# Rebalancing the sparse tail: a ninth degree group, ScalarE slots in the tail units, earlier tile-0 steps, and the overflow-flag reduction on other PSUM banks

A Trainium2 kernel in raw Bass, reviewed for correctness before it was run.

## The reference

~~~python
import numpy as np
import jax
import jax.numpy as jnp
def _softmax(x, axis=-1):
    return jax.nn.softmax(x, axis=axis)
def _gelu(x):
    return jax.nn.gelu(x, approximate=True)
def _silu(x):
    return jax.nn.silu(x)
def _sigmoid(x):
    return jax.nn.sigmoid(x)
def _layernorm(x, axis=-1, eps=1e-5):
    m = jnp.mean(x, axis=axis, keepdims=True)
    v = jnp.var(x, axis=axis, keepdims=True)
    return (x - m) / jnp.sqrt(v + eps)
def _scatter_add(tgt, idx, src, axis=0):
    return tgt.at[idx].add(src)
def _segment_sum(src, seg, n):
    return jax.ops.segment_sum(src, seg, n)
kernel_name = 'mk_adj_preln_d1_adj_256_b18c82'
def setup_inputs(seed: int = 0):
    np.random.seed(seed)
    _w = jnp.asarray
    def _rec_inputs():
        import jax
        import jax.numpy as jnp
        _gk = jax.random.key(seed)
        x = -0.000929 + 1 * jax.random.normal(jax.random.fold_in(_gk, 1), (8192, 256), jnp.float32)
        _w = (1.0 + jnp.arange(8192, dtype=jnp.float32)) ** -0.5
        _w = _w / _w.mean()
        _pij = jnp.clip(0.00195312 * _w[:, None] * _w[None, :], 0.0, 1.0)
        _a = jax.random.uniform(jax.random.fold_in(_gk, 2), (8192, 8192)) < _pij
        _a = jnp.logical_or(_a, jnp.eye(8192, dtype=bool))
        _af = _a.astype(jnp.float32)
        _af = _af * jax.random.uniform(jax.random.fold_in(_gk, 3), (8192, 8192), jnp.float32, 0.05, 1)
        adj = _af
        return x, adj
    x, adj = _rec_inputs()
    def _L0_gnn_setup():
        import jax, jax.numpy as jnp
        import numpy as np
        N = 4096
        IN = 256
        H = 8
        D = 32
        ALPHA = 0.2
        key = jax.random.key(seed)
        ks = jax.random.split(key, 9)
        xav = lambda k, sh: jax.random.normal(k, sh, jnp.float32) * np.float32(np.sqrt(2.0 / (sh[0] + sh[-1])))
        return {'x': jax.random.normal(ks[0], (N, IN), jnp.float32), 'adj_matrix': jax.random.uniform(ks[1], (N, N), jnp.float32), 'W': xav(ks[2], (H * D, IN)), 'We': xav(ks[3], (H, 1)), 'be': jnp.zeros((H,), jnp.float32), 'a_src': xav(ks[4], (H, D)), 'a_dst': xav(ks[5], (H, D)), 'Wr': xav(ks[6], (H * D, IN)), 'br': jnp.zeros((H * D,), jnp.float32)}
    _L0_gnn_all = _L0_gnn_setup()
    _L0_gnn_in = {k: v for k, v in _L0_gnn_all.items() if k in ('W', 'We', 'be', 'a_src', 'a_dst', 'Wr', 'br', )}
    del _L0_gnn_all
    return {
        "x": x,
        "adj": adj,
        "L0_gnn_W": _L0_gnn_in["W"],
        "L0_gnn_We": _L0_gnn_in["We"],
        "L0_gnn_be": _L0_gnn_in["be"],
        "L0_gnn_a_src": _L0_gnn_in["a_src"],
        "L0_gnn_a_dst": _L0_gnn_in["a_dst"],
        "L0_gnn_Wr": _L0_gnn_in["Wr"],
        "L0_gnn_br": _L0_gnn_in["br"],
    }
def reference(x, adj, L0_gnn_W, L0_gnn_We, L0_gnn_be, L0_gnn_a_src, L0_gnn_a_dst, L0_gnn_Wr, L0_gnn_br):
    import jax
    import jax.numpy as jnp
    def _L0_gnn_ref(x, adj_matrix, W, We, be, a_src, a_dst, Wr, br):
        import jax, jax.numpy as jnp
        import numpy as np
        N = 4096
        IN = 256
        H = 8
        D = 32
        ALPHA = 0.2
        n = x.shape[0]
        h = (x @ W.T).reshape(n, H, D)
        s_src = jnp.einsum('nhd,hd->nh', h, a_src)
        s_dst = jnp.einsum('nhd,hd->nh', h, a_dst)
        attn = s_src[:, None, :] + s_dst[None, :, :]
        attn = attn + adj_matrix[:, :, None] * We[:, 0] + be
        mask = (adj_matrix > 0)[:, :, None]
        attn = jnp.where(mask, attn, -jnp.inf)
        attn = jax.nn.leaky_relu(attn, ALPHA)
        attn = jax.nn.softmax(attn, axis=1)
        h_out = jnp.einsum('ijh,jhd->ihd', attn, h).reshape(n, H * D)
        return h_out + x @ Wr.T + br
    h = jnp.maximum(_layernorm(x, axis=-1), 0.0)
    x = x + _L0_gnn_ref(h, adj, L0_gnn_W, L0_gnn_We, L0_gnn_be, L0_gnn_a_src, L0_gnn_a_dst, L0_gnn_Wr, L0_gnn_br)
    return x
_drawn_inputs = setup_inputs
def setup_inputs(seed=0):
    import zlib
    import numpy as np
    out = dict(_drawn_inputs(seed))
    spreads = {'L0_gnn_be': (0.0, 2.0), 'L0_gnn_br': (0.0, 0.1)}
    factors = {'L0_gnn_We': 2.95, 'L0_gnn_a_src': 2.996}
    for name, (base, spread) in spreads.items():
        noise = np.random.default_rng([zlib.crc32(name.encode()), seed]).standard_normal(out[name].shape)
        drawn = base * np.exp(spread * noise) if base else spread * noise
        out[name] = jnp.asarray(drawn.astype(out[name].dtype))
    for name, factor in factors.items():
        out[name] = (out[name] * factor).astype(out[name].dtype)
    return out
~~~

## The kernel before

This version passed the check below.

Parts that the change does not touch are left out, as marked.

~~~python
from contextlib import ExitStack
import numpy as np
import concourse.bass as bass
from concourse import mybir
ALU = mybir.AluOpType
ACT = mybir.ActivationFunctionType
F32 = mybir.dt.float32
U32 = mybir.dt.uint32
I32 = mybir.dt.int32
BF16 = mybir.dt.bfloat16
AX_X = mybir.AxisListType.X
P = 128
N = 8192
IN = 256
H = 8
D = 32
HD = H * D
TILES = N // P
UNITS = TILES // 2
ROW = HD + H
ALPHA = 0.2
EPS = 1e-5
NEG = -1e30
PAD = 8
JBITS = 17
LOW = (1 << JBITS) - 1
GSLOTS = 81
LANES = 4
PIECES = 8
PIECE = N // PIECES
FIRST = 1
HEAD = 9
GROUPS = ((4, (50, 32, 28, 24)),
          (8, (36, 26, 24, 22, 20, 18, 17, 15)),
          (16, (29, 20, 18, 16, 15, 14, 13, 11)),
          (24, (25, 17, 15, 14, 13, 12, 11, 9)),
          (32, (22, 15, 14, 13, 12, 11, 10, 8)),
          (40, (23, 15, 13, 12, 10, 9, 8, 7)),
          (48, (23, 13, 12, 11, 10, 9, 8, 7)),
          (56, (20, 13, 11, 10, 9, 8, 7, 6)))
DIRECT = (75, 61, 58)
SEGS = {1: (35, 2.3), 2: (26, 2.0), 3: (19, 2.0), 4: (17, 1.9), 8: (14, 2.1), 14: (12, 1.8), 16: (9, 2.0), 24: (9, 2.1), 32: (7, 2.0),
        48: (7, 1.6)}
FOUND = (5, 7, 10, 12, 15, 16, 18, 20, 21, 22)
LEAD = 13
GMAX = max(len(ks) for _, ks in GROUPS)
KLIST = max(ks[0] for _, ks in GROUPS)
KMAX = 8 * (max(DIRECT) // 8 + 1)
VMAX = 8 * max(n for n, _ in SEGS.values())
WIDE = max(len(ks) * (HEAD + 2 * ks[0]) for _, ks in GROUPS)
RANKS = max(len(ks) * (ks[0] + 1) for _, ks in GROUPS)
OUTS = 4
LATE = 3
RES_FIRST = 13
GROUP = 8
HALF = N // 2
QUARTER = N // 4
STEPS = 4 * H
DST_BUFS = 3
TAIL = 51
SMALL_FROM = 50
SMALL = (GSLOTS * ROW - N // 2 - DST_BUFS * QUARTER - 4 * 512) // ROW
MASKED = -2.0 ** 100
PACE = 9.0
ASIDE_HEAD = 5
HOOKED = 6
class Source:
    def __init__(self, t, K, group, place):
        self.t, self.K, self.group, self.place = t, K, group, place
        self.segs, self.power = SEGS[max(a for a in SEGS if a <= t)]
        self.rounds = K // 8 + 1
class Unit:
    def __init__(self, u, K, source, group, place):
        self.u, self.K, self.source, self.group, self.place = u, K, source, group, place
        self.act_slots = 0 if u >= TAIL else K // 2 if K < 18 else 10 if K < 20 or K > 38 else 14 if K < 32 else 16
        self.ring_slots = SMALL if u >= SMALL_FROM else GSLOTS
        self.parts = 2 if K < 30 else 3 if K < 40 else 8
    def dve_parts(self):
        n = self.K - self.act_slots
        cuts = [n * i // self.parts for i in range(self.parts + 1)]
        return list(zip(cuts[:-1], cuts[1:]))
    def slots(self, lo, hi):
        at, n = (self.ring + lo) % self.ring_slots, hi - lo
        first = min(n, self.ring_slots - at)
        return [(lo, at, first)] + ([(lo + first, 0, n - first)] if n > first else [])
    def slot(self, k):
        return self.slots(k, k + 1)[0][1]
class Group:
    def __init__(self, g, t0, ks):
        self.g, self.t0, self.ks, self.n, self.K = g, t0, ks, len(ks), ks[0]
        self.W, self.D = HEAD + 2 * ks[0], ks[0] + 1
        self.first = t0 - FIRST
        self.listed = t0 + self.n - FIRST
def plan():
    sources = [Source(FIRST + i, K, None, None) for i, K in enumerate(DIRECT)]
    units = [Unit(i, K, sources[i], None, None) for i, K in enumerate(DIRECT)]
    groups = []
    for g, (t0, ks) in enumerate(GROUPS):
        group = Group(g, t0, ks)
        groups.append(group)
        for i, K in enumerate(ks):
            sources.append(Source(t0 + i, group.K, group, i))
            units.append(Unit(len(units), K, None, group, i))
    found = [FOUND[u] if u < len(FOUND) else min(len(sources), u + LEAD) for u in range(len(units))]
    for group in groups:
        group.ranked_at = min(u for u in range(len(units)) if found[u] >= group.listed)
        group.placed_at = min(group.ranked_at + 1, group.first - 2)
        group.at_once = group.placed_at == group.ranked_at
        group.dealt_after = min(max(group.placed_at + 1, group.first - 3), group.first - 1)
        group.loaded_after = min(group.dealt_after + 1, group.first - 1)
    at, owner, part_sums, acts, issued = 0, [None] * GSLOTS, 0, 0, 0
    for un in units:
        if un.u == SMALL_FROM:
            at = 0
        un.ring = at
        un.free_at = [owner[un.slot(k)] for k in range(un.K)]
        un.parts_before, un.act_before = part_sums, acts
        for n, (lo, hi) in enumerate(un.dve_parts()):
            for k in range(lo, hi):
                owner[un.slot(k)] = ("part_sum", part_sums + n + 1)
        for k in range(un.K - un.act_slots, un.K):
            owner[un.slot(k)] = ("tile_sum", un.u + 1)
        part_sums += un.parts
        acts += un.act_slots
        at = (at + un.K) % un.ring_slots
        un.gather_seq = issued
        issued += un.K
        if un.u >= LATE:
            units[un.u - LATE].store_seq = issued
            issued += 1
        for group in groups:
            if group.dealt_after == un.u:
                group.deal_seq = issued
                issued += group.n
            if group.loaded_after == un.u:
                group.load_seq = issued
                issued += 1
    for un in units[-LATE:]:
        un.store_seq = issued
        issued += 1
    passed, taken = 0.0, 0
    for un in units:
        passed += 1.35 * (un.K + 1) if un.u >= TAIL else 0.0
        un.steps = range(taken, min(STEPS, int(passed / PACE)))
        taken = max(taken, un.steps.stop)
    assert taken <= 4 * ASIDE_HEAD
    return sources, units, groups, found, taken
def segments(n, power):
    bounds = [0]
    for s in range(1, n + 1):
        bounds.append(max(bounds[-1] + 8, int(round(N * (s / n) ** power))))
    return bounds
def gat_kernel(nc, x, adj, W, We, be, a_src, a_dst, Wr, br, out):
    table = nc.dram_tensor("table", (N + PAD, ROW), F32, kind="Internal").ap()
    resid = nc.dram_tensor("resid", (N, HD), F32, kind="Internal").ap()
    dst_rows = nc.dram_tensor("dst_rows", (H, N), F32, kind="Internal").ap()
    normed = nc.dram_tensor("normed", (UNITS, P, 2 * IN), F32, kind="Internal").ap()
    with ExitStack() as ctx:
        sources, units, groups, found, steps_taken = plan()
        lists = [nc.dram_tensor(f"lists{group.g}", (group.n * P, group.W), F32, kind="Internal").ap() for group in groups]
        def sb(name, shape, dt=F32):
            return ctx.enter_context(nc.sbuf_tensor(name, shape, dt))
        def sem(name):
            return ctx.enter_context(nc.semaphore(name))
        banks = ctx.enter_context(nc.psum_tensor("banks", [P, 8, 512], F32))
        ps_hnT = banks[:, 0:2, :].rearrange("p u (b n) -> p u b n", b=2)
        ps_hd = banks[:, 2:6, 0:ROW + H].rearrange("p (u b) n -> p u b n", u=2)
        ps_res = banks[:, 4:6, 0:HD]
        ps_dst = banks[:, 6, :]
        ps_w, ps_w2 = banks[:, 6, :], banks[:, 7, :]
        ps_sum = banks[:, 0:2, 0:HD]
        ps_pt = [banks[:, q, :] for q in (2, 3, 6, 7)]
        ps_acc = banks[0:D, 4:6, 0:P]
        ps_out = banks[:, 4:6, 256:256 + D]
        ps_rank, ps_above = banks[:, 2, :], banks[:, 3, :]
        ps_flag, ps_flag_row = banks[:, 4, 384:512], banks[:, 5, 384:512]
        ident = sb("ident", [P, P])
        ones = sb("ones", [P, P])
        w_all = sb("w_all", [P, 2, 528])
        eps = sb("eps", [P, 1])
        br_all = sb("br_all", [P, HD])
        be_all = sb("be_all", [P, H])
        we_all = sb("we_all", [P, H])
        seg_base = {(n, w): sb(f"seg_base{n}_{int(10 * w)}", [P, n * 8]) for n, w in sorted({(so.segs, so.power) for so in sources})}
        s_all = sb("s_all", [P, TILES, H])
        flags = sb("flags", [P, TILES])
        flagT = sb("flagT", [TILES, 1])
        flag_row = sb("flag_row", [1, TILES], I32)
        group_row = sb("group_row", [1, TILES // GROUP], I32)
        any_row = sb("any_row", [1, 1], I32)
        adj_sb = sb("adj_sb", [P, 2, N])
        arena = sb("arena", [P, max(GSLOTS * ROW + 4 * WIDE + 2 * IN, 3 * N)])
        gath = arena[:, 0:GSLOTS * ROW].rearrange("p (k r) -> p k r", r=ROW)
        stage, dealt = (arena[:, GSLOTS * ROW + i * 2 * WIDE:GSLOTS * ROW + (i + 1) * 2 * WIDE].rearrange(
            "p (b w) -> p b w", b=2) for i in range(2))
        work = sb("work", [P, max(5 * VMAX + 4 * KMAX, 2 * TILES * D)])
        val8, idx8, jpad, key_lo, key_hi = (work[:, i * VMAX:(i + 1) * VMAX] for i in range(5))
        idx8, jpad, key_lo, key_hi = (w.bitcast(U32) for w in (idx8, jpad, key_lo, key_hi))
        slot_lo, slot_hi = (work[:, 5 * VMAX + i * KMAX:5 * VMAX + (i + 1) * KMAX].bitcast(U32) for i in range(2))
        ahi = sb("ahi", [P, KMAX], U32)
        own = [sb(f"own{i}", [P, HEAD + 2 * K]) for i, K in enumerate(DIRECT)]
        ids = sb("ids", [P, TILES], U32)
        left = [5 * VMAX + 2 * KMAX]
        def spare(width):
            left[0] += width
            assert left[0] <= 2 * TILES * D
            return work[:, left[0] - width:left[0]]
        numbers = spare(KLIST + 1)
        limits = spare(len(GROUPS) * (KLIST + 1)).rearrange("p (g d) -> p g d", d=KLIST + 1)
        valid = spare(GMAX * KLIST)
        degree = sb("degree", [P, GMAX])
        same = spare(RANKS)
        above = spare(RANKS)
        above_sum = sb("above_sum", [P, KLIST + 1])
        excess = sb("excess", [P, KLIST + 1])
        over = sb("over", [P, 1])
# ... lines 217 to 227 left out
        def sums_of(u):
            return out_sb[u % OUTS if u < TAIL or u % OUTS < 2 else 2 + u % OUTS]
        hx_two = sb("hx_two", [P, 2, 2 * IN])
        lists_end = GSLOTS * ROW + 4 * WIDE
# ... lines 232 to 274 left out
        first_a = adj_sb[:, 1, :]
        first_u = [arena[:, 0:N] if h in (ASIDE_HEAD, ASIDE_HEAD + 2) else adj_sb[:, 0, :] for h in range(H)]
        assert SMALL * ROW >= N
        def own_on_vector(h, r):
            return r % 2 == 1 or h >= ASIDE_HEAD
        def turned_before(h):
            if h == ASIDE_HEAD:
                return None
            return h - 2 if h > ASIDE_HEAD else h - 1
        first_res, first_out = prob[:, 0, 20 * H:20 * H + HD], prob[:, 1, 20 * H:20 * H + HD]
        first_max, first_top, first_leak, first_nmax, first_den, first_rec = (
            own[0][:, lo:hi] for lo, hi in ((0, 4), (4, 6), (6, 8), (8, 10), (10, 12), (12, 14)))
        first_sum = own[0][:, 16:24].rearrange("p (b r) -> p b r", b=2)
        S = {n: sem(n) for n in (
# ... lines 289 to 299 left out
            "landed0", "landed1", "landed2", "landed3", "z1", "z2", "z3", "z_ready", "exped", "summed_p", "recip",
            "weighted", "part_sum", "tile_sum", "evac",
            "fl_t", "fl_max", "fl_row", "fl_ready", "gr_ready", "act_weighted", "flag_init",
            "d_adj", "d_free", "d_mask", "d_ot", "d_oT", "d_dst0", "d_dst1", "d_w", "d_h0", "d_h1", "d_acc", "d_u1", "d_m1", "d_m2", "d_m", "d_leak", "d_own", "d_src", "d_exp",
# ... lines 304 to 333 left out
        def listed(eng, un):
            if un.group is None:
                eng.wait_ge(S["decoded"], un.u + 1)
            else:
                landed(eng, un.group.load_seq + 1)
        segs_before = [sum(so.segs for so in sources[:c]) for c in range(len(sources))]
        def scans_of(so, n):
            return sum(lo < (n + 1) * PIECE for lo in segments(so.segs, so.power)[:-1])
# ... lines 342 to 345 left out
        def _(sp):
# ... lines 347 to 375 left out
            with sp.Fori(3, UNITS // 4) as i:
                for q in range(4):
                    load_rows(4 * i + q, q)
            for c in range(1, len(sources)):
                for n in range(PIECES):
                    load_piece(c, n)
# ... lines 382 to 388 left out
            sp.dma_start(first_res, resid[0:P, :]).then_inc(S["t_res"], 16)
            for i in range(STEPS):
                h, r = divmod(i, 4)
                if i >= DST_BUFS:
# ... lines 393 to 419 left out
        def _(pool):
# ... lines 421 to 437 left out
            for group in groups:
                room = [P * sum(K > d for K in group.ks) for d in range(group.D)]
                edges = [d for d in range(group.D) if d == 0 or room[d] != room[d - 1]] + [group.D]
                for lo, hi in zip(edges[:-1], edges[1:]):
                    last = pool.memset(limits[:, group.g, lo:hi], float(room[lo]))
# ... lines 443 to 491 left out
            def store(un):
                pool.wait_ge(S["evac"], un.u + 1)
                if un.place in (None, 0):
                    rows = un.group.t0 + un.group.n if un.group else un.source.t + 1
                    for b in range(3):
                        if rows > b:
# ... lines 498 to 536 left out
        def _(dve):
# ... lines 538 to 545 left out
            def normalize(u, q):
                i = u // 4 if isinstance(u, int) else u >> 2
                dve.wait_ge(S[f"x_in{q}"], 16 * i + 16)
                for b in range(2):
# ... lines 550 to 557 left out
                dve.wait_ge(S["rstd_done"], u + 1)
                if not isinstance(u, int) or u >= 2:
                    dve.wait_ge(S["hnT_ps"], u - 1)
                for b in range(2):
# ... lines 562 to 564 left out
            def add_biases(u, q):
# ... lines 566 to 570 left out
                dve.sem_inc(S["x_free"], 1)
            sorted_before = [2 * sum(so.rounds for so in sources[:c]) for c in range(len(sources))]
            def scan(c, s):
                so = sources[c]
# ... lines 575 to 586 left out
            def keys(c):
                so = sources[c]
                VN = 8 * so.segs
# ... lines 590 to 609 left out
            def sort_step(c, m):
# ... lines 611 to 619 left out
                elif q < so.rounds - 1:
                    v.match_replace(kl, sl, kl, 0.0)
                    v.match_replace(kh, sh, kh, 0.0).then_inc(S["sorted_"], 1)
                else:
                    v.tensor_scalar(ahi[:, 0:so.K], slot_hi[:, 0:so.K], JBITS, 0x7FFFFFFF, ALU.logical_shift_left,
                                    ALU.bitwise_and).then_inc(S["sorted_"], 1)
# ... lines 626 to 732 left out
            def weight(un):
                dve.wait_ge(S["exped"], un.u + 1)
                for lo, hi in un.dve_parts():
# ... lines 736 to 739 left out
                    last.then_inc(S["weighted"], 1)
            def evacuate(un):
                u = un.u
                dve.wait_ge(S["tile_sum"], u + 1)
# ... lines 744 to 746 left out
                v.tensor_tensor(sums_of(u).rearrange("p (h d) -> p h d", d=D),
                                ps_sum[:, u % 2, :].rearrange("p (h d) -> p h d", d=D),
                                rinv[:, u % 2, :].unsqueeze(2).to_broadcast([P, H, D]), ALU.mult).then_inc(S["evac"], 1)
            def first_scores(i):
                h, r = divmod(i, 4)
# ... lines 752 to 761 left out
                if own_on_vector(h, r):
                    before = turned_before(h)
                    if before is None:
                        dve.wait_ge(S["tile_sum"], len(units))
                    elif before >= 0:
                        dve.wait_ge(S["t_tr"], before * 16 + 4 * r + 4)
                    v.tensor_scalar(u, first_a[:, cols], we_all[:, h:h + 1], s_all[:, 0, h:h + 1], ALU.mult, ALU.add
                                    ).then_inc(S["t_own_v"], 1)
                    dve.wait_ge(S["t_own_v"], len(own_done))
                else:
                    dve.wait_ge(S["t_own"], len(own_done))
                dve.wait_ge(S["t_w"], i + 1)
                v.tensor_tensor_reduce(u, u, w, 1.0, -3e38, ALU.add, ALU.max, first_max[:, r:r + 1]).then_inc(S["t_u"], 1)
# ... lines 775 to 785 left out
            def first_finish(h):
# ... lines 787 to 795 left out
                v.scalar_tensor_tensor(out=first_out[:, h * D:(h + 1) * D], in0=ps_out[:, b, :],
                                       scalar=first_rec[:, b:b + 1], in1=first_res[:, h * D:(h + 1) * D],
                                       op0=ALU.mult, op1=ALU.add).then_inc(S["t_fin"], 1)
            def first_step(i):
                if i < STEPS:
                    first_scores(i)
                if i % 4 == 1 and i >= 9:
                    first_finish(i // 4 - 2)
            def flag_columns():
                dve.wait_ge(S["fl_t"], 1)
                v.tensor_reduce(flagT[:, :], ps_flag[0:TILES, 0:P], AX_X, ALU.max).then_inc(S["fl_max"], 1)
            def flag_rows():
                dve.wait_ge(S["fl_row"], 1)
                v.tensor_scalar(flag_row[:, :], ps_flag_row[0:1, 0:TILES], 0.0, None, ALU.is_gt).then_inc(S["fl_ready"], 1)
                dve.wait_ge(S["fl_ready"], 1)
                v.tensor_reduce(group_row[:, :], flag_row[:, :].rearrange("p (g r) -> p g r", r=GROUP), AX_X, ALU.max
# ... lines 812 to 814 left out
            done_finds = 1
            for un in units[:TAIL]:
                at_once = [group for group in groups if group.at_once and group.ranked_at == un.u]
                while done_finds < found[un.u] - (not at_once):
                    find(done_finds)
                    for m in range(2 * sources[done_finds].rounds):
                        sort_step(done_finds, m)
                    decode(done_finds)
                    done_finds += 1
                for group in at_once:
                    count(group)
                c = done_finds if done_finds < found[un.u] else None
                steps = 0 if c is None else 2 * sources[c].rounds
                if c is not None:
                    find(c)
                for m in range(max(steps, 4)):
                    if m < steps:
                        sort_step(c, m)
                    if m < 4:
                        softmax_step(un, m)
                if c is not None:
                    decode(c)
                    done_finds += 1
                if un.u:
                    evacuate(units[un.u - 1])
                for group in groups:
                    if group.placed_at == un.u:
                        place(group)
                for m in range(4, 7):
                    softmax_step(un, m)
                weight(un)
                for group in groups:
                    if group.ranked_at == un.u and not group.at_once:
                        count(group)
            for un in units[TAIL:]:
                for m in range(4):
                    softmax_step(un, m)
                for group in groups:
                    if group.placed_at == un.u:
                        place(group)
                if un.u == TAIL + 1:
                    flag_columns()
                if un.u == TAIL + 2:
                    flag_rows()
                for i in un.steps:
                    first_step(i)
                evacuate(units[un.u - 1])
                for m in range(4, 7):
                    softmax_step(un, m)
                weight(un)
            evacuate(units[-1])
            for i in range(steps_taken, STEPS + 4):
                first_step(i)
            first_finish(H - 1)
            done = dve.alloc_register("dense_dve")
            dve.reg_mov(done, 0)
            def dense_tile(dve, t):
                    n = dve.snap(done)
                    dve.wait_ge(S["d_adj"], n * 16 + 16)
                    v.tensor_scalar(bias_m, a_t, 0.0, NEG, ALU.is_le, ALU.mult).then_inc(S["d_mask"], 1)
                    hold(dve, S["d_mask"], n + 1)
                    def scores(g, h, b):
                        u = [u_sb[b][:, r * HALF:(r + 1) * HALF] for r in range(2)]
                        def leak(r):
                            v.scalar_tensor_tensor(out=u[r], in0=u[r], scalar=ALPHA, in1=u[r],
                                                   op0=ALU.mult, op1=ALU.max).then_inc(S["d_leak"], 1)
                        hold(dve, S["d_pv"], g + 1)
                        v.tensor_scalar(u[0], a_t[:, 0:HALF], we_all[:, bass.ds(h, 1)],
                                        s_all[:, bass.ds(t, 1), bass.ds(h, 1)].rearrange("p a h -> p (a h)"),
                                        ALU.mult, ALU.add).then_inc(S["d_own"], 1)
                        for r in range(2):
                            dve.wait_ge(S[f"d_dst{r}"], n * (16 * H) + (h * 16 + 16))
                            w = dst_bc[:, r * HALF:(r + 1) * HALF]
                            v.tensor_tensor(w, w, bias_m[:, r * HALF:(r + 1) * HALF], ALU.add).then_inc(S["d_w"], 1)
                        for r in range(2):
                            hold(dve, S["d_src"] if r else S["d_own"], g + 1)
                            hold(dve, S["d_w"], g * 2 + (r + 1))
                            v.tensor_tensor_reduce(u[r], u[r], dst_bc[:, r * HALF:(r + 1) * HALF], 1.0, -3e38,
                                                   ALU.add, ALU.max, umax[:, r:r + 1]).then_inc(S["d_u1"], 1)
                        dve.wait_ge(S["d_u1"], g * 2 + 3)
                        leak(0)
                        dve.wait_ge(S["d_u1"], g * 2 + 4)
                        v.tensor_tensor(ushift[:, b:b + 1], umax[:, 0:1], umax[:, 1:2], ALU.max).then_inc(S["d_m1"], 1)
                        dve.wait_ge(S["d_m1"], g + 1)
                        v.scalar_tensor_tensor(out=uleak[:, b:b + 1], in0=ushift[:, b:b + 1], scalar=ALPHA,
                                               in1=ushift[:, b:b + 1], op0=ALU.mult, op1=ALU.max
                                               ).then_inc(S["d_m2"], 1)
                        dve.wait_ge(S["d_m2"], g + 1)
                        v.tensor_scalar(nmax[:, b:b + 1], uleak[:, b:b + 1], -1.0, None, ALU.mult
                                        ).then_inc(S["d_m"], 1)
                        leak(1)
                    def finish(g, h, b):
                        dve.wait_ge(S["d_exp"], g * 2 + 2)
                        v.tensor_tensor(uden[:, b:b + 1], uden2[:, b, 0:1], uden2[:, b, 1:2], ALU.add
# ... lines 909 to 917 left out
                    G = n * H
# ... lines 919 to 931 left out
        def _(act):
# ... lines 933 to 937 left out
            def relu(u, q):
                act.wait_ge(S["hnT_ps"], u + 1)
                if not isinstance(u, int) or u >= 4:
                    act.wait_ge(S[f"normed_out{q}"], (u // 4 if isinstance(u, int) else u >> 2) * 16)
                s.activation(hnT[:, q, :, :], ps_hnT[:, q % 2, :, :], ACT.Relu).then_inc(S["hnT_done"], 1)
            def copies(u, q):
                act.wait_ge(S["proj_done"], u + 1)
                if not isinstance(u, int) or u >= 2:
                    half = u // 2 if isinstance(u, int) else u >> 1
                    act.wait_ge(S[f"hd_out{q % 2}"], half * 16)
                    act.wait_ge(S["s_done"], u - 1)
# ... lines 949 to 981 left out
            def exps(un):
# ... lines 983 to 987 left out
                act.wait_ge(S["exped"], u + 1)
                for k in range(K - un.act_slots, K):
                    for h in range(H):
                        g = gath[:, un.slot(k), h * D:(h + 1) * D]
# ... lines 992 to 1026 left out
            def first_sums_out(h):
# ... lines 1028 to 1031 left out
                s.activation(ot_sb[:, h % 2, :], ps_acc[:, h % 2, :], ACT.Copy).then_inc(S["t_ot"], 1)
            def first_step(i):
                h, r = divmod(i, 4)
                if h:
# ... lines 1036 to 1041 left out
                    for q in range(4 * r, 4 * r + 4):
# ... lines 1043 to 1046 left out
                        s.activation(first_pt[q % 4], ps_pt[q % 4], ACT.Copy).then_inc(S["t_ev"], 1)
                if h < H and r == (1 if h else 3):
                    if h == 0:
                        landed(act, units[TAIL - 1].store_seq + 1)
                        act.wait_ge(S["over_c"], len(groups))
                        act.wait_ge(S["flag_b"], TILES - FIRST)
                        for b in range(2):
# ... lines 1054 to 1067 left out
            for un in units:
                late = un.u + 1 < len(units) and (un.steps or units[un.u + 1].place == 0)
                if un.u + 1 < len(units) and not late:
                    prepare(units[un.u + 1])
                for i in un.steps:
                    first_step(i)
                exps(un)
                if late:
                    prepare(units[un.u + 1])
                if un.u and RES_FIRST + un.u - 1 < TILES:
                    residual(RES_FIRST + un.u - 1)
            for i in range(steps_taken, STEPS + 4):
                first_step(i)
            first_sums_out(H - 1)
            act.wait_ge(S["t_fin"], H)
# ... lines 1083 to 1086 left out
            def dense_tile(act, t):
# ... lines 1088 to 1115 left out
                    G = n * H
# ... lines 1117 to 1133 left out
        def _(pe):
# ... lines 1135 to 1156 left out
            def maps(u, q):
                pe.wait_ge(S["hnT_done"], u + 1)
                if not isinstance(u, int) or u >= 2:
                    pe.wait_ge(S["hd_copied"], u - 1)
                q4, q = q, q % 2
# ... lines 1162 to 1186 left out
            def tile_sums(un):
                u, K = un.u, un.K
                if u >= 2:
                    pe.wait_ge(S["evac"], u - 1)
                for n, (lo, hi) in enumerate(un.dve_parts()):
                    pe.wait_ge(S["weighted"], un.parts_before + n + 1)
# ... lines 1193 to 1195 left out
                    last.then_inc(S["part_sum"], 1)
                if not un.act_slots:
                    pe.wait_ge(S["part_sum"], un.parts_before + un.parts)
                    pe.sem_inc(S["tile_sum"], 1)
                    return
                for n in range(un.act_slots):
                    k = K - un.act_slots + n
                    pe.wait_ge(S["act_weighted"], un.act_before + n + 1)
                    last = m.matmul(ps_sum[:, u % 2, :], ident[:, :], gath[:, un.slot(k), 0:HD],
# ... lines 1205 to 1224 left out
            for t in range(RES_FIRST):
                residual(t)
            def first_step(i):
                h, r = i // 4 - 1, i % 4
                if h < 0:
# ... lines 1230 to 1233 left out
                    m.transpose(ps_out[:, g % 2, :], ot_sb[:, g % 2, :], ident[0:D, 0:D]).then_inc(S["t_oT"], 1)
                def weighted(q):
                    if q == 0:
                        pe.wait_ge(S[f"t_h{h % 2}"], 16 * (h // 2 + 1))
                    pe.wait_ge(S["t_ev"], h * 16 + q + 1)
                    for j in range(4):
                        last = m.matmul(ps_acc[:, h % 2, :], hv[:, 4 * q + j, :], first_pt[q % 4][:, j * P:(j + 1) * P],
                                        start=(q == 0 and j == 0), stop=(q == 15 and j == 3))
                    last.then_inc(S["t_used"], 1)
                pe.wait_ge(S["t_exp"], 4 * h + r + 1)
                for q in range(4 * r, 4 * r + 4):
                    for j in range(4):
                        last = m.transpose(ps_pt[q % 4][:, j * P:(j + 1) * P],
                                           first_u[h][:, (4 * q + j) * P:(4 * q + j + 1) * P], ident[:, :])
                    last.then_inc(S["t_tr"], 1)
                    if q == 1 and h:
                        turn_back(h - 1)
                    if q >= 2:
                        weighted(q - 2)
                if r == 3:
                    weighted(14)
                    weighted(15)
                    if h == H - 1:
                        turn_back(h)
            for un in units:
                for group in groups:
                    if group.at_once and group.ranked_at == un.u:
                        ranks(group)
                ahead = units[un.u + 1].steps if un.u >= TAIL and un.u + 1 < len(units) else []
                if un.u == TAIL:
                    for i in un.steps:
                        first_step(i)
                for i in ahead:
                    first_step(i)
                tile_sums(un)
                if RES_FIRST + un.u < TILES:
                    residual(RES_FIRST + un.u)
                for group in groups:
                    if group.ranked_at == un.u and not group.at_once:
                        ranks(group)
                if un.u == TAIL:
                    pe.wait_ge(S["over_c"], len(groups))
                    pe.wait_ge(S["flag_b"], TILES - FIRST)
                    m.transpose(ps_flag[0:TILES, 0:P], flags[:, :], ident[:, :]).then_inc(S["fl_t"], 1)
                if un.u == TAIL + 1:
                    pe.wait_ge(S["fl_max"], 1)
                    m.matmul(ps_flag_row[0:1, 0:TILES], flagT[:, :], ident[0:TILES, 0:TILES], start=True, stop=True
                             ).then_inc(S["fl_row"], 1)
            for i in range(steps_taken, STEPS + 4):
                first_step(i)
            pe.sem_inc(S["d_pv"], 2)
            pe.sem_inc(S["d_used"], 4)
            done = pe.alloc_register("dense_pe")
            pe.reg_mov(done, 0)
            def dense_tile(pe, t):
                    n = pe.snap(done)
                    def turn_back(g, b):
                        hold(pe, S["d_ot"], g + 1)
                        m.transpose(ps_out[:, b, :], ot_sb[:, b, :], ident[0:D, 0:D]).then_inc(S["d_oT"], 1)
                    def head(h, b, landed, first=False):
                        g = n * H + h
                        pe.wait_ge(S[f"d_h{b}"], n * (16 * H // 2) + landed)
                        hv = h_sb[b][:, :].rearrange("p (c d) -> p c d", d=D)
                        def weighted(q):
                            pe.wait_ge(S["d_ev"], g * 16 + (q + 1))
                            for r in range(4):
                                last = m.matmul(ps_acc[:, b, :], hv[:, 4 * q + r, :],
                                                pt_sb[q % 4][:, r * P:(r + 1) * P], start=(q == 0 and r == 0),
                                                stop=(q == 15 and r == 3))
                            return last.then_inc(S["d_used"], 1)
                        for q in range(16):
                            if q % 8 == 0:
                                pe.wait_ge(S["d_exp"], g * 2 + (q // 8 + 1))
                            for r in range(4):
                                last = m.transpose(ps_pt[q % 4][:, r * P:(r + 1) * P],
                                                   u_sb[b][:, (4 * q + r) * P:(4 * q + r + 1) * P], ident[:, :])
                            last.then_inc(S["d_tr"], 1)
                            if q == 1 and not first:
                                turn_back(g - 1, 1 - b)
                            if q >= 2:
                                weighted(q - 2)
                        weighted(14)
                        weighted(15)
                        pe.wait_ge(S["d_used"], (g + 1) * 16 + 4)
                        pe.sem_inc(S["d_pv"], 1)
                        pe.sem_inc(S["d_acc"], 1)
                    head(0, 0, 16, first=True)
                    with pe.Fori(0, H // 2 - 1) as hp:
                        head(hp * 2 + 1, 1, hp * 16 + 16)
                        head(hp * 2 + 2, 0, hp * 16 + 32)
# ... lines 1324 to 1327 left out
_INS = ["x", "adj", "L0_gnn_W", "L0_gnn_We", "L0_gnn_be", "L0_gnn_a_src", "L0_gnn_a_dst", "L0_gnn_Wr", "L0_gnn_br"]
_OUTS = [((N, HD), "float32")]
def kernel(**inputs):
# ... lines 1331 to 1336 left out
    for name in _INS:
        a = _np.ascontiguousarray(inputs[name])
        arrays[f"in_{name}_dram"] = a
        args.append(nc.dram_tensor(f"in_{name}_dram", a.shape, _mybir.dt.from_np(a.dtype), kind="ExternalInput").ap())
    for i, (shape, dtype) in enumerate(_OUTS):
        dt = _mybir.dt.from_np(_np.dtype(dtype))
        args.append(nc.dram_tensor(f"out_{i}_dram", shape, dt, kind="ExternalOutput").ap())
    gat_kernel(nc, *args)
    r = _run(nc, [arrays], core_ids=[0])
    got = tuple(r.results[0][f"out_{i}_dram"] for i in range(len(_OUTS)))
    return got[0]
~~~

## The change

The change splits the last degree group into two groups of four tiles, retunes the schedule of finds, and gives ScalarE a third of the slots in the tail units, which VectorE used to weight alone. Two extra steps' worth of the first tile's dense work is brought into the start of the tail. The reduction of the overflow flags moves from spare columns of banks 4 and 5 to banks 0 and 1. TensorE now does its part between the tile-0 steps that follow the last unit, once `ps_sum` has been evacuated.

~~~diff
--- before.py
+++ after.py
@@ -36,13 +36,14 @@
           (24, (25, 17, 15, 14, 13, 12, 11, 9)),
           (32, (22, 15, 14, 13, 12, 11, 10, 8)),
           (40, (23, 15, 13, 12, 10, 9, 8, 7)),
           (48, (23, 13, 12, 11, 10, 9, 8, 7)),
-          (56, (20, 13, 11, 10, 9, 8, 7, 6)))
+          (56, (20, 11, 9, 8)),
+          (60, (18, 11, 9, 7)))
 DIRECT = (75, 61, 58)
 SEGS = {1: (35, 2.3), 2: (26, 2.0), 3: (19, 2.0), 4: (17, 1.9), 8: (14, 2.1), 14: (12, 1.8), 16: (9, 2.0), 24: (9, 2.1), 32: (7, 2.0),
         48: (7, 1.6)}
-FOUND = (5, 7, 10, 12, 15, 16, 18, 20, 21, 22)
+FOUND = (5, 8, 11, 14, 16, 17, 18, 20, 21, 22)
 LEAD = 13
 GMAX = max(len(ks) for _, ks in GROUPS)
 KLIST = max(ks[0] for _, ks in GROUPS)
 KMAX = 8 * (max(DIRECT) // 8 + 1)
@@ -71,9 +72,9 @@
         self.rounds = K // 8 + 1
 class Unit:
     def __init__(self, u, K, source, group, place):
         self.u, self.K, self.source, self.group, self.place = u, K, source, group, place
-        self.act_slots = 0 if u >= TAIL else K // 2 if K < 18 else 10 if K < 20 or K > 38 else 14 if K < 32 else 16
+        self.act_slots = K // 3 if u >= TAIL else K // 2 if K < 18 else 10 if K < 20 or K > 38 else 14 if K < 32 else 16
         self.ring_slots = SMALL if u >= SMALL_FROM else GSLOTS
         self.parts = 2 if K < 30 else 3 if K < 40 else 8
     def dve_parts(self):
         n = self.K - self.act_slots
@@ -139,10 +140,10 @@
         un.store_seq = issued
         issued += 1
     passed, taken = 0.0, 0
     for un in units:
-        passed += 1.35 * (un.K + 1) if un.u >= TAIL else 0.0
-        un.steps = range(taken, min(STEPS, int(passed / PACE)))
+        passed += (1.35 * (un.K + 1) if un.u >= TAIL else 0.0) + (2 * PACE if un.u == TAIL else 0.0)
+        un.steps = range(taken, min(4 * ASIDE_HEAD, int(passed / PACE)))
         taken = max(taken, un.steps.stop)
     assert taken <= 4 * ASIDE_HEAD
     return sources, units, groups, found, taken
 def segments(n, power):
@@ -172,9 +173,9 @@
         ps_pt = [banks[:, q, :] for q in (2, 3, 6, 7)]
         ps_acc = banks[0:D, 4:6, 0:P]
         ps_out = banks[:, 4:6, 256:256 + D]
         ps_rank, ps_above = banks[:, 2, :], banks[:, 3, :]
-        ps_flag, ps_flag_row = banks[:, 4, 384:512], banks[:, 5, 384:512]
+        ps_flag, ps_flag_row = banks[:, 0, :], banks[:, 1, :]
         ident = sb("ident", [P, P])
         ones = sb("ones", [P, P])
         w_all = sb("w_all", [P, 2, 528])
         eps = sb("eps", [P, 1])
@@ -851,21 +852,25 @@
                     softmax_step(un, m)
                 for group in groups:
                     if group.placed_at == un.u:
                         place(group)
+                for i in un.steps:
+                    first_step(i)
+                evacuate(units[un.u - 1])
                 if un.u == TAIL + 1:
                     flag_columns()
                 if un.u == TAIL + 2:
                     flag_rows()
-                for i in un.steps:
-                    first_step(i)
-                evacuate(units[un.u - 1])
                 for m in range(4, 7):
                     softmax_step(un, m)
                 weight(un)
             evacuate(units[-1])
             for i in range(steps_taken, STEPS + 4):
                 first_step(i)
+                if i == 27:
+                    flag_columns()
+                if i == 30:
+                    flag_rows()
             first_finish(H - 1)
             done = dve.alloc_register("dense_dve")
             dve.reg_mov(done, 0)
             def dense_tile(dve, t):
@@ -1270,18 +1275,19 @@
                     residual(RES_FIRST + un.u)
                 for group in groups:
                     if group.ranked_at == un.u and not group.at_once:
                         ranks(group)
-                if un.u == TAIL:
+            for i in range(steps_taken, STEPS + 4):
+                first_step(i)
+                if i == 26:
+                    pe.wait_ge(S["evac"], len(units))
                     pe.wait_ge(S["over_c"], len(groups))
                     pe.wait_ge(S["flag_b"], TILES - FIRST)
                     m.transpose(ps_flag[0:TILES, 0:P], flags[:, :], ident[:, :]).then_inc(S["fl_t"], 1)
-                if un.u == TAIL + 1:
+                if i == 28:
                     pe.wait_ge(S["fl_max"], 1)
                     m.matmul(ps_flag_row[0:1, 0:TILES], flagT[:, :], ident[0:TILES, 0:TILES], start=True, stop=True
                              ).then_inc(S["fl_row"], 1)
-            for i in range(steps_taken, STEPS + 4):
-                first_step(i)
             pe.sem_inc(S["d_pv"], 2)
             pe.sem_inc(S["d_used"], 4)
             done = pe.alloc_register("dense_pe")
             pe.reg_mov(done, 0)
~~~

## The check

The check is the build for the chip, then a run in the instruction-level simulator with its race detector on. The run must end, and the outputs must be finite and agree with the reference within bounds. The ways it can end:

A. it passes
B. a data race: two accesses to the same memory (SBUF, PSUM or DRAM) that nothing orders, a PSUM bank conflict among them
C. a semaphore race: a wait that different increments can meet, or an increment or clear that is not ordered with a wait and can change what the wait sees
D. deadlock or hang: instructions wait on each other for ever, whether the build finds the cycle, the simulator stops, or the run times out
E. NaN or inf turns up in an output or on the way
F. wrong values: finite, but they differ from the reference by more than the check allows
G. a read of memory that was never written or still holds another tile's data, or an access out of bounds
H. the build refuses the kernel: no space, an operand or instruction that the hardware rules do not allow, or a check of the builder such as low-precision accumulation
I. the chip stops the program with an error

## The review, before the run

**Flag reduction: least trusted.** Three semaphores carry it: PE raises `fl_t`, DVE answers with `fl_max`, and PE raises `fl_row`.

On PE, the only instruction that increments `fl_t` is now the transpose under `if i == 26:`. It sits in `for i in range(steps_taken, STEPS + 4)`, which begins after `for un in units:` has ended. `steps_taken` is at most 20, so i = 26 does occur there, but only after `tile_sums` of all 63 units.

On DVE, calls were added at `i == 27` and `i == 30`. The old calls were not removed. They only moved below `evacuate(units[un.u - 1])` in `for un in units[TAIL:]`:
- `if un.u == TAIL + 1: flag_columns()`
- `if un.u == TAIL + 2: flag_rows()`

Trace with TAIL = 51:
- At unit 52 DVE does softmax steps 0 to 3, first steps 3 and 4 and `evacuate(units[51])`. It then enters `flag_columns()`, whose first line is `dve.wait_ge(S["fl_t"], 1)`. `fl_t` is 0.
- Softmax steps 4 to 6 and `weight(un)` of unit 52 come later in the same in-order stream.
- Units 0 to 51 have 24 + 15 + 17 + 16 + 48 + 10 = 130 parts, so `weighted` stands at 130 at most.
- PE can get no further than `tile_sums(52)`, where it waits for `weighted` >= `un.parts_before + n + 1` = 131.
- Only DVE's `weight(52)` supplies the 131st increment, and only PE after unit 62 supplies `fl_t`.

That is a closed cycle. No other shown code raises either semaphore, and both conditions are static, so timing cannot open it. Before the change PE sent `fl_t` at `un.u == TAIL`, ahead of `tile_sums(52)`, and the same DVE call was sound.

**The late calls alone would work.** PE step 26 needs `t_exp` for head 5, whose scores are DVE steps 20 to 23. DVE then waits after step 27. PE waits for `fl_max` after step 28, and DVE waits for `fl_row` after step 30. The retained early calls are what break this.

**Banks 0 and 1.** These hold `ps_sum`. PE waits `evac >= len(units)` before writing flags there, which orders the overwrite. Leaving banks 4 and 5 is sensible. The Trainium skill's PSUM page says a starting matmul clears the written-bits of the whole bank over its quadrants, and `ps_acc` now accumulates there earlier.

**Tail ScalarE slots.** `act_slots = K // 3` is at least 2 here. `plan()` records those slots as `("tile_sum", u + 1)` and counts them in `act_before`. PE takes its existing `act_weighted` path. DVE parts remain non-empty (K = 7 leaves 5 slots for 2 parts). Safe.

**Earlier first steps.** Unit 51 now takes steps 0 to 2 and unit 52 takes 3 and 4. ACT step 3 waits for the store of unit 50. Pool issues that store after the gathers of unit 53, which reuse ring slots 0 to 3 of unit 50, freed before then. `evacuate(50)` runs on DVE at unit 51. No cycle found there. The cap of `4 * ASIDE_HEAD` keeps arena-backed heads out of the tail.

**Groups.** There are still 63 units. Group 60 is ranked at 50 and placed at 51, as the old last group was. Group 56 is ranked at 46, placed at 47, dealt after 52 and loaded after 53, ahead of unit 55. `over_c` waits use `len(groups)`, so nine is followed.

**Space.** `limits` grows from 408 to 459 columns. The visible `spare` total is about 3062 of 4096. `WIDE`, `RANKS` and `GMAX` do not change.

**FOUND.** Group 4 is still ranked at unit 1 and group 8 at unit 4. Source 15 is now found at unit 4, after group 4 is dealt at unit 2, so its staging buffer can be free.

**Numerics.** The smaller bounds are guarded by the overflow flags and the dense fallback. They come into play only if the run gets that far.

Chances: A 2, B 2, C 1, D 92, E 0, F 1, G 1, H 1, I 0.

Forecast: D.

## The result

The version deadlocked.

~~~text
DeadlockException: Deadlock detected!
simulate(): machine quiescent with 45 timeline(s) still parked — deadlock:
  core 0 I-15366: parked on SemWait { wait: SyncWait { sync_type: semaphore, id: 216, ant_name: Some("fl_t"), wait_mode: sem_ge_imm, wait_value: Some(1), wait_reg: None }, receive_overhead_ns: 7 }
  core 0 I-15368: parked on DeviceAcquire { device: Engine { engine: DVE, component: WAIT_STAGE }, role: OTHER, parts: DeviceParts { mask: 65535, mode: 0 } }
  core 0 I-15370: parked on DeviceAcquire { device: Engine { engine: DVE, component: WAIT_STAGE }, role: OTHER, parts: DeviceParts { mask: 65535, mode: 0 } }
  core 0 I-15372: parked on DeviceAcquire { device: Engine { engine: DVE, component: WAIT_STAGE }, role: OTHER, parts: DeviceParts { mask: 65535, mode: 0 } }
  core 0 I-15373: parked on DeviceAcquire { device: Engine { engine: DVE, component: WAIT_STAGE }, role: OTHER, parts: DeviceParts { mask: 65535, mode: 0 } }
  core 0 I-15377: parked on DeviceAcquire { device: Engine { engine: DVE, component: WAIT_STAGE }, role: OTHER, parts: DeviceParts { mask: 65535, mode: 0 } }
  core 0 I-1539: parked on SemWait { wait: SyncWait { sync_type: semaphore, id: 111, ant_name: Some("t_u"), wait_mode: sem_ge_imm, wait_value: Some(6), wait_reg: None }, receive_overhead_ns: 0 }
  core 0 I-21565: parked on SemWait { wait: SyncWait { sync_type: semaphore, id: 208, ant_name: Some("z_ready"), wait_mode: sem_ge_imm, wait_value: Some(54), wait_reg: None }, receive_overhead_ns: 4 }
  core 0 I-25345: parked on DeviceAcquire { device: Engine { engine: PE, component: WAIT_STAGE }, role: OTHER, parts: DeviceParts { mask: 65535, mode: 0 } }
  core 0 I-25345: parked on SemWait { wait: SyncWait { sync_type: semaphore, id: 212, ant_name: Some("weighted"), wait_mode: sem_ge_imm, wait_value: Some(131), wait_reg: None }, receive_overhead_ns: 29 }
  core 0 I-25346: parked on DeviceAcquire { device: Engine { engine: PE, component: WAIT_STAGE }, role: OTHER, parts: DeviceParts { mask: 65535, mode: 0 } }
  core 0 I-25347: parked on DeviceAcquire { device: Engine { engine: PE, component: WAIT_STAGE }, role: OTHER, parts: DeviceParts { mask: 65535, mode: 0 } }
  core 0 I-25349: parked on DeviceAcquire { device: Engine { engine: PE, component: WAIT_STAGE }, role: OTHER, parts: DeviceParts { mask: 65535, mode: 0 } }
  core 0 I-25350: parked on DeviceAcquire { device: Engine { engine: PE, component: WAIT_STAGE }, role: OTHER, parts: DeviceParts { mask: 65535, mode: 0 } }
[cut]
~~~

## The repair

A later version passed the same check. Against the failing version:

~~~diff
--- before.py
+++ after.py
@@ -850,22 +850,18 @@
             for un in units[TAIL:]:
                 for m in range(4):
                     softmax_step(un, m)
                 for group in groups:
                     if group.placed_at == un.u:
                         place(group)
                 for i in un.steps:
                     first_step(i)
                 evacuate(units[un.u - 1])
-                if un.u == TAIL + 1:
-                    flag_columns()
-                if un.u == TAIL + 2:
-                    flag_rows()
                 for m in range(4, 7):
                     softmax_step(un, m)
                 weight(un)
             evacuate(units[-1])
             for i in range(steps_taken, STEPS + 4):
                 first_step(i)
                 if i == 27:
                     flag_columns()
                 if i == 30:
~~~

## Why

**The fault.** The flag reduction is a handshake between TensorE (PE) and VectorE (DVE). PE raises `fl_t`, DVE answers with `fl_max`, and PE raises `fl_row`. The change moved the PE half to the loop after the last unit. On DVE it added matching late calls but kept the early ones, which only moved below `evacuate(units[un.u - 1])`:

- `if un.u == TAIL + 1:` still calls `flag_columns()`
- `if un.u == TAIL + 2:` still calls `flag_rows()`

**Code order on DVE, unit 52 (`TAIL + 1`).**
1. Softmax steps 0 to 3, `first_step` for the unit's steps, and `evacuate(units[51])` (no group is placed at unit 52).
2. `flag_columns()`, whose first line is `dve.wait_ge(S["fl_t"], 1)`.
3. Softmax steps 4 to 6, then `weight(un)`, which raises `weighted` once per part.

**Code order on PE.**
1. `tile_sums` of unit 52, which waits `pe.wait_ge(S["weighted"], un.parts_before + n + 1)`.
2. `tile_sums` of units 53 to 62.
3. Only then the loop `for i in range(steps_taken, STEPS + 4)`. At `i == 26` it issues the transpose with `.then_inc(S["fl_t"], 1)`, the only increment of `fl_t` printed.

DVE's wait therefore stands before its `weight(52)`, and PE's wait for `weight(52)` stands before its `fl_t`. Each engine holds what the other needs, and both conditions are fixed when the program is built.

**The arithmetic.** Units 0 to 51 have 24 + 15 + 17 + 16 + 48 + 10 = 130 parts, so the first part of unit 52 needs the value 131. The message shows both of these waits. I-15366 is parked on `fl_t` with value 1, with instructions queued behind it at the DVE wait stage. I-25345 is parked on `weighted` with value 131, with others queued at the PE wait stage.

Two further parked waits fit. Unit 51 (K = 10) takes steps 0 to 2, since (1.35 × 11 + 18) / 9 is about 3.6. Unit 52 (K = 9) takes steps 3 and 4. DVE has thus run five scoring steps, so `t_u` cannot reach 6. A wait for `z_ready` at 54 would be unit 53's if it follows the `u + 1` form. The lines holding these two waits are left out, so their owners are inferred.

**Why the earlier version ran.** PE sent the transpose at `un.u == TAIL`, after `tile_sums(51)` and before `tile_sums(52)`. The same early DVE call then waited on something PE could reach.

**The repair.** It deletes the four lines of the early calls and nothing else. DVE now goes on to `weight(52)`, PE finishes the units, and only the late pair remains.

That pair is ordered:
- PE raises `fl_t` after step 26, and DVE waits for it after step 27.
- DVE raises `fl_max` there, and PE waits for it after step 28.
- PE then raises `fl_row`, and DVE waits for it after step 30.

This is a cure, since the cycle itself is gone, and the passing run confirms it.

**What had no part in it.** The split last group, the new `FOUND`, `K // 3` ScalarE slots, the earlier tile-0 steps, the `4 * ASIDE_HEAD` cap and the move to banks 0 and 1 all remain in the version that passed.

**Not settled.** The list is cut, so other parked instructions are not seen. Whether restoring the early PE transpose instead would also have worked is not run. Its bank 0 then belongs to `ps_sum`, which is still in use at that point.

## On a chip

A chip would hang too: both waits sit in in-order streams and neither increment can ever be reached, as the code shows. The Trainium skill's page "Debugging Trainium Hangs" lists an unsatisfiable set of semaphore waits among the causes of a kernel-level hang, so an execute timeout is to be expected; no chip run is shown.

## The review in hindsight

The review was right, in letter and in cause. The deciding step was to check the other side of the moved code: "The old calls were not removed. They only moved below `evacuate(units[un.u - 1])`". The late DVE calls look like a complete move when read alone. The kept early calls show when every call site of `flag_columns` and `flag_rows` is listed and set against the place of the PE increment it waits for.

It then placed both waits in code order and counted the parts of units 0 to 51, arriving at 131, the value the simulator printed for `weighted`. Its claim that "The late calls alone would work" was borne out by the repair, which deletes only the early calls. The items it closed as safe also stand in the version that passed. No real flaw shows.

## What to carry to other kernels

When one half of a semaphore handshake moves, list every site of the other half and find the increment that each wait needs; a call added at the new place does not remove the old one. For each wait, place it and its increment in their engines' in-order streams, and ask what the holder must first get from the waiter. A wait put ahead of work that the engine due to signal it needs before signalling closes a cycle whatever the timing.
